# A change to a kernel

A Trainium2 kernel in raw Bass. Each change is traced through the code before it is run; then its result is given, and at the end why.

## The reference

~~~python
import numpy as np
import jax
import jax.numpy as jnp
def _softmax(x, axis=-1):
    return jax.nn.softmax(x, axis=axis)
def _gelu(x):
    return jax.nn.gelu(x, approximate=True)
def _silu(x):
    return jax.nn.silu(x)
def _sigmoid(x):
    return jax.nn.sigmoid(x)
def _layernorm(x, axis=-1, eps=1e-05):
    m = jnp.mean(x, axis=axis, keepdims=True)
    v = jnp.var(x, axis=axis, keepdims=True)
    return (x - m) / jnp.sqrt(v + eps)
def _scatter_add(tgt, idx, src, axis=0):
    return tgt.at[idx].add(src)
def _segment_sum(src, seg, n):
    return jax.ops.segment_sum(src, seg, n)
kernel_name = 'mk_macaron_d1_jaxref_r8_5de910'
def setup_inputs(seed: int=0):
    np.random.seed(seed)
    _w = jnp.asarray
    def _L0_attn_setup():
        import jax, jax.numpy as jnp
        import numpy as np
        BATCH, SEQ, D_MODEL, STATE_DIM = (8, 256, 128, 128)
        def _cayley_circulant_eigenvalues(a_params, n):
            half_n = n // 2
            a_full = jnp.zeros((n,), dtype=a_params.dtype)
            a_full = a_full.at[1:half_n].set(a_params[:half_n - 1])
            a_full = a_full.at[half_n + 1:].set(-a_params[:half_n - 1][::-1])
            omega = jnp.fft.fft(a_full).imag
            w2 = omega * omega
            denom = 1.0 + w2
            return ((1.0 - w2) / denom + 1j * (-2.0 * omega / denom)).astype(jnp.complex64)
        key = jax.random.key(seed)
        k1, k2, k3, k4 = jax.random.split(key, 4)
        u = jax.random.normal(k1, (BATCH, SEQ, D_MODEL), dtype=jnp.float32)
        a_params = jax.random.normal(k2, (STATE_DIM // 2,), dtype=jnp.float32) * 0.1
        B_w = jax.random.normal(k3, (STATE_DIM, D_MODEL), dtype=jnp.float32) / np.sqrt(D_MODEL).astype(np.float32)
        C_w = jax.random.normal(k4, (D_MODEL, STATE_DIM), dtype=jnp.float32) / np.sqrt(STATE_DIM).astype(np.float32)
        D = jnp.zeros((D_MODEL,), dtype=jnp.float32)
        return {'u': u, 'a_params': a_params, 'B_w': B_w, 'C_w': C_w, 'D': D}
    _L0_attn_in = _L0_attn_setup()
    def _L0_ffn_setup():
        import jax, jax.numpy as jnp
        import numpy as np
        B, S, D = (4, 256, 128)
        E = 8
        F = 512
        T = B * S
        CAP = 160
        key = jax.random.key(seed)
        k1, k2, k3, k4 = jax.random.split(key, 4)
        inputs = jax.random.normal(k1, (B, S, D), dtype=jnp.float32)
        gate_w = jax.random.normal(k2, (D, E), dtype=jnp.float32) / np.sqrt(D)
        w1 = jax.random.normal(k3, (E, D, F), dtype=jnp.float32) / np.sqrt(D)
        w2 = jax.random.normal(k4, (E, F, D), dtype=jnp.float32) / np.sqrt(F)
        return {'inputs': inputs, 'gate_w': gate_w, 'w1': w1, 'w2': w2}
    _L0_ffn_in = _L0_ffn_setup()
    _d = {'L0_attn_u': _L0_attn_in['u'], 'L0_attn_a_params': _L0_attn_in['a_params'], 'L0_attn_B_w': _L0_attn_in['B_w'], 'L0_attn_C_w': _L0_attn_in['C_w'], 'L0_attn_D': _L0_attn_in['D'], 'L0_ffn_gate_w': _L0_ffn_in['gate_w'], 'L0_ffn_w1': _L0_ffn_in['w1'], 'L0_ffn_w2': _L0_ffn_in['w2']}
    _x0 = _d['L0_attn_u']
    _d['L0_attn_u'] = jax.random.normal(jax.random.fold_in(jax.random.key(seed), 1), (8, 512, 128), dtype=_x0.dtype)
    del _x0
    return _d
def reference(L0_attn_u, L0_attn_a_params, L0_attn_B_w, L0_attn_C_w, L0_attn_D, L0_ffn_gate_w, L0_ffn_w1, L0_ffn_w2):
    def _L0_attn_ref(u, a_params, B_w, C_w, D):
        import jax, jax.numpy as jnp
        import numpy as np
        BATCH, SEQ, D_MODEL, STATE_DIM = (8, 256, 128, 128)
        def _cayley_circulant_eigenvalues(a_params, n):
            half_n = n // 2
            a_full = jnp.zeros((n,), dtype=a_params.dtype)
            a_full = a_full.at[1:half_n].set(a_params[:half_n - 1])
            a_full = a_full.at[half_n + 1:].set(-a_params[:half_n - 1][::-1])
            omega = jnp.fft.fft(a_full).imag
            w2 = omega * omega
            denom = 1.0 + w2
            return ((1.0 - w2) / denom + 1j * (-2.0 * omega / denom)).astype(jnp.complex64)
        n = B_w.shape[0]
        lambdas = _cayley_circulant_eigenvalues(a_params, n)
        Bu = jnp.einsum('bsd,nd->bsn', u, B_w)
        def step(h, bu_t):
            Wh = jnp.fft.ifft(lambdas * jnp.fft.fft(h.astype(jnp.float32))).real.astype(h.dtype)
            h_new = Wh + bu_t
            return (h_new, h_new)
        h0 = jnp.zeros((u.shape[0], n), dtype=u.dtype)
        _, hs = jax.lax.scan(step, h0, jnp.swapaxes(Bu, 0, 1))
        y = jnp.einsum('sbn,dn->bsd', hs, C_w) + D * u
        return y
    def _L0_ffn_ref(inputs, gate_w, w1, w2):
        import jax, jax.numpy as jnp
        import numpy as np
        B, S, D = (4, 256, 128)
        E = 8
        F = 512
        T = B * S
        CAP = 160
        tokens = inputs.reshape(-1, D)
        logits = tokens @ gate_w
        probs = jax.nn.softmax(logits, axis=-1)
        expert_idx = jnp.argmax(probs, axis=-1)
        mask1 = jax.nn.one_hot(expert_idx, E, dtype=tokens.dtype)
        pos = (jnp.cumsum(mask1, axis=0) - 1.0).astype(jnp.int32)
        sec_mask = mask1[:, :, None] * jax.nn.one_hot(pos, CAP, dtype=tokens.dtype)
        combine_weights = probs[:, :, None] * sec_mask
        expert_input = jnp.einsum('tec,td->ecd', sec_mask, tokens)
        h = jax.nn.relu(jnp.einsum('ecd,edf->ecf', expert_input, w1))
        expert_output = jnp.einsum('ecf,efd->ecd', h, w2)
        out = jnp.einsum('tec,ecd->td', combine_weights, expert_output)
        return out.reshape(inputs.shape)
    x = L0_attn_u
    x = x + 0.5 * _L0_ffn_ref(_layernorm(x, axis=-1), L0_ffn_gate_w, L0_ffn_w1, L0_ffn_w2)
    x = x + _L0_attn_ref(_layernorm(x, axis=-1), L0_attn_a_params, L0_attn_B_w, L0_attn_C_w, L0_attn_D)
    x = x + 0.5 * _L0_ffn_ref(_layernorm(x, axis=-1), L0_ffn_gate_w, L0_ffn_w1, L0_ffn_w2)
    return x
_drawn_inputs = setup_inputs
def setup_inputs(seed=0):
    import zlib
    import numpy as np
    out = dict(_drawn_inputs(seed))
    spreads = {'L0_attn_D': (0.0, 0.8)}
    factors = {}
    for name, (base, spread) in spreads.items():
        noise = np.random.default_rng([zlib.crc32(name.encode()), seed]).standard_normal(out[name].shape)
        drawn = base * np.exp(spread * noise) if base else spread * noise
        out[name] = jnp.asarray(drawn.astype(out[name].dtype))
    for name, factor in factors.items():
        out[name] = (out[name] * factor).astype(out[name].dtype)
    return out
~~~

## The kernel

This version passes the check below.

~~~python
import concourse.bass as bass
from concourse import mybir
from contextlib import ExitStack
def macaron_moe_ssm_kernel(nc, x_in, x_turned, a_params, b_w, c_w_turned, d_skip, gate_w, w1, w2, const_center, const_early, const_late, out):
    F32, F16, BF16, I32, U32 = (mybir.dt.float32, mybir.dt.float16, mybir.dt.bfloat16, mybir.dt.int32,
                                mybir.dt.uint32)
    ALU, ACT, AX = mybir.AluOpType, mybir.ActivationFunctionType, mybir.AxisListType.X
    NB, SEQ, D = x_in.shape
    E, _, F = w1.shape
    P = 128
    T = NB * SEQ
    TB = SEQ // P
    NT = T // P
    CAP = 160
    SLOTS = E * CAP
    NS = SLOTS // P
    FC = F // P
    HC = FC // 2
    Q = 32
    NQ = SLOTS // Q
    PIECES = [[(0, NB)], [(0, 3), (3, 6), (6, NB)]]
    HALF = NT // 2
    WARM_SLOTS, WARM_SSM = 9, 8
    SKIP = 2.0 * T
    EPS = 1e-5
    ctx = ExitStack()
    with ctx:
        def sb(name, shape, dt=F32):
            return ctx.enter_context(nc.sbuf_tensor(name, shape, dt))
        def sem(name):
            return ctx.enter_context(nc.semaphore(name))
        bank = [ctx.enter_context(nc.psum_tensor(f"bank{i}", [P, 512], F32)) for i in range(8)]
        center = sb("center", [P, P])
        ce = sb("ce", [P, const_early.shape[1]])
        cl = sb("cl", [P, const_late.shape[1]])
        at = [0]
        def part(n):
            at[0] += n
            return ce[:, at[0] - n:at[0]]
        ident, sines = part(P), part(P)
        tri_less_one, rev, iota_q, iota_nq, token1 = part(P), part(E), part(Q), part(NQ), part(NT)
        basis_in, basis_out, basis_turned = cl[:, 0:2 * P], cl[:, 2 * P:3 * P], cl[:, 3 * P:4 * P]
        tri_bf = sb("tri_bf", [P, P], BF16)
        rev_bf = sb("rev_bf", [P, E], BF16)
        token1_half = sb("token1_half", [P, NT], F16)
        quad_no = sb("quad_no", [P, NQ, NT], F16)
        place_no = sb("place_no", [P, Q, NT], F16)
        warm_in = sb("warm_in", [P, SEQ], BF16)
        ones_bf = sb("ones_bf", [P, P], BF16)
        restart = [[sb(f"restart{n}_{k}", [P, E, (b1 - b0) * TB], BF16) for k, (b0, b1) in enumerate(PIECES[n])]
                   for n in range(2)]
        eps = sb("eps", [P, 1])
        par = sb("par", [P // 2, 1])
        bw = sb("bw", [P, D])
        cwT = sb("cwT", [P, D])
        dsk = sb("dsk", [P, D])
        gate = sb("gate", [P, E])
        gate_c = sb("gate_c", [P, Q])
        w1s = sb("w1s", [P, E, F])
        w2s = sb("w2s", [P, E, FC, D])
        xt = sb("xt", [P, T])
        x1 = sb("x1", [P, NT, D])
        x2 = sb("x2", [P, NT, D])
        xT = sb("xT", [P, 2, SEQ])
        lgT = sb("lgT", [P, 2, SEQ])
        top = sb("top", [P, NT])
        is_top = sb("is_top", [P, NT, E], BF16)
        key = sb("key", [P, NT, E], BF16)
        top_key = sb("top_key", [P, NT])
        chosen = [[sb(f"chosen{n}_{k}", [P, E, (b1 - b0) * TB], BF16) for k, (b0, b1) in enumerate(PIECES[n])]
                  for n in range(2)]
        counted = [[sb(f"counted{n}_{k}", [P, E, (b1 - b0) * TB], BF16) for k, (b0, b1) in enumerate(PIECES[n])]
                   for n in range(2)]
        own_count = sb("own_count", [P, E, NT])
        count = sb("count", [P, NT])
        over = sb("over", [P, NT])
        slot_f = sb("slot_f", [P, NT])
        slot_i = sb("slot_i", [P, NT], I32)
        split_i = sb("split_i", [P, 2, NT], I32)
        split_f = sb("split_f", [P, 2, NT], F16)
        hot_place = sb("hot_place", [P, Q, NT], F16)
        hot_quad = sb("hot_quad", [P, NQ, NT], F16)
        hot_tok = sb("hot_tok", [P, NQ, NT], F16)
        found = sb("found", [Q, 2, NQ])
        unfilled = sb("unfilled", [Q, NQ])
        tok_lo = sb("tok_lo", [Q, NQ])
        tok_hi = sb("tok_hi", [Q, NQ])
        tok_f = sb("tok_f", [Q, NQ])
        tok = sb("tok", [P, NS], U32)
        xg = sb("xg", [P, NS, D])
        xc = sb("xc", [P, NS, D])
        xcT = sb("xcT", [P, SLOTS])
        gstat = sb("gstat", [P, NS, 6])
        gmv = sb("gmv", [P, NS, 2])
        gsd = sb("gsd", [P, NS])
        grs = sb("grs", [P, NS])
        lg = sb("lg", [P, NS, E])
        lgx = sb("lgx", [P, NS])
        pe_ = sb("prob_e", [P, NS, E])
        psm = sb("prob_sum", [P, NS])
        prc = sb("prob_rc", [P, NS])
        gscale = sb("gscale", [P, NS])
        hT = sb("hT", [P, 2, FC, CAP])
        eoT = sb("eoT", [P, SLOTS])
        xnew = sb("xnew", [P, NS, D])
        om = sb("om", [P, 4])
        ct = sb("ct", [P, SEQ + 1])
        st = sb("st", [P, SEQ + 1])
        tmp = sb("tmp", [P, 2, SEQ // 2])
        bt = sb("bt", [P, 2 * P])
        g1 = sb("g1", [P, D])
        g2 = sb("g2", [P, D])
        sstat = sb("sstat", [P, 2, TB, 6])
        smv = sb("smv", [P, 2, TB, 2])
        ssd = sb("ssd", [P, 2, TB])
        srs = sb("srs", [P, 2, TB])
        snb = sb("snb", [P, 2, TB])
        u = sb("u", [P, 2, TB, D])
        ud = sb("ud", [P, TB, D])
        w = sb("w", [P, 2, TB, D])
        uT = sb("uT", [P, 2, SEQ])
        vq = sb("vq", [P, SEQ])
        va = sb("va", [P, SEQ])
        vb = sb("vb", [P, SEQ])
        z = sb("z", [P, SEQ])
        zc = sb("zc", [P, 2, SEQ])
        zs = sb("zs", [P, 2, SEQ])
        x1_dram = nc.dram_tensor("x1_scratch", [T, D], F32, kind="Internal").ap()
        x_rows = x_in.rearrange("b s d -> (b s) d")
        out_rows = out.rearrange("b s d -> (b s) d")
        def tiles(rows, b):
            return rows[b * SEQ:(b + 1) * SEQ, :].rearrange("(c p) d -> p c d", p=P)
        eps_set, d_center = sem("eps_set"), sem("d_center")
        d_early, d_late, d_gate, d_par, d_bw, d_cw, d_dsk = (sem(f"d_{n}") for n in
                                                             ("early", "late", "gate", "par", "bw", "cw", "dsk"))
        d_w1 = [sem(f"d_w1_{i}") for i in range(2)]
        d_w2 = [sem(f"d_w2_{i}") for i in range(2)]
        d_xt = [sem(f"d_xt{b}") for b in range(NB)]
        d_x1 = [sem(f"d_x1_{b}") for b in range(NB)]
        d_fill = sem("d_fill")
        d_gather = [sem(f"d_gather{j}") for j in range(NS)]
        d_scatter = sem("d_scatter")
        d_out = sem("d_out")
        pool_set, pool_chain, dve_chain = sem("pool_set"), sem("pool_chain"), sem("dve_chain")
        set_ps, set_sb = sem("set_ps"), sem("set_sb")
        gate_ps, gate_sb, omega_ps, tables = sem("gate_ps"), sem("gate_sb"), sem("omega_ps"), sem("tables")
        xT_ps, xT_sb, logits = sem("xT_ps"), sem("xT_sb"), sem("logits")
        lgT_ps, lgT_sb = sem("lgT_ps"), sem("lgT_sb")
        def piece(n, k):
            return n * len(PIECES[0]) + k
        marked, ranked, rank_read, hot, placed, indexed = (sem(n) for n in ("marked", "ranked", "rank_read", "hot",
                                                                            "placed", "indexed"))
        centered, slotT_ps, slotT_sb, slot_logits = (sem(n) for n in ("centered", "slotT_ps", "slotT_sb", "slot_logits"))
        gvar, gsd_r, lg_r, pe_r = (sem(n) for n in ("gvar", "gsd_r", "lg_r", "pe_r"))
        h_ps, h_sb, eo_ps, eo_sb, row_ps, row_sb = (sem(n) for n in ("h_ps", "h_sb", "eo_ps", "eo_sb", "row_ps", "row_sb"))
        svar, ssd_r, snb_r, u_r, ud_r, w_r = (sem(n) for n in ("svar", "ssd_r", "snb_r", "u_r", "ud_r", "w_r"))
        uT_ps, uT_sb, v_ps, vq_sb, va_r, vb_r, z_r = (sem(n) for n in ("uT_ps", "uT_sb", "v_ps", "vq_sb", "va_r", "vb_r", "z_r"))
        zc_r, zs_r, y_ps, x2_r = (sem(n) for n in ("zc_r", "zs_r", "y_ps", "x2_r"))
        def experts_before(j):
            return -(-(j + 1) * P // CAP)
        def tiles_before(e):
            return -(-(e + 1) * CAP // P)
        pe_steps = [(s[0], int(s[1])) for s in
                    "i0 i1 u0 i2 u1 d0 i3 i4 l0 l1 l2 u2 i5 i6 d1 u3 l3 l4 i7 i8 d2 l5 l6 i9 u4 l7 l8 l9 d3".split()]
        dve_steps = [(s[0], int(s[1])) for s in "i0 i1 i2 i3 i4 i5 i6 d0 i7 i8 d1 i9 l0 d2 d3".split()]
        pe_out = dve_out = 0
        for e in range(4, E + 1):
            if e < E:
                pe_steps += [("u", e + 1)] * (e + 1 < E) + [("d", e)]
            while pe_out < NS and experts_before(pe_out) <= e:
                pe_steps.append(("o", pe_out))
                pe_out += 1
        for e in range(4, E + 1):
            while dve_out < NS and experts_before(dve_out) <= e:
                dve_steps.append(("o", dve_out))
                dve_out += 1
                if dve_out == 2:
                    dve_steps.append(("d", 4))
            if 4 < e < E:
                dve_steps.append(("d", e))
        block = ctx.enter_context(nc.Block())
        @block.sync
        def _(sp):
            for b in range(NB):
                sp.dma_start(xt[:, b * SEQ:(b + 1) * SEQ], x_turned[:, b * SEQ:(b + 1) * SEQ]).then_inc(d_xt[b], 16)
            for i in range(2):
                h = slice(i * E // 2, (i + 1) * E // 2)
                sp.dma_start(w1s[:, h, :], w1[h].rearrange("e d f -> d e f")).then_inc(d_w1[i], 16)
                for e in range(i * E // 2, (i + 1) * E // 2):
                    sp.dma_start(w2s[:, e, :, :], w2[e].rearrange("(c p) d -> p c d", p=P)).then_inc(d_w2[i], 16)
            sp.dma_start(x1_dram, x_rows).then_inc(d_fill, 16)
            sp.wait_ge(d_fill, 16)
            sp.wait_ge(d_scatter, 16 * NS)
            for b in range(NB):
                sp.dma_start(x1[:, b * TB:(b + 1) * TB, :], tiles(x1_dram, b)).then_inc(d_x1[b], 16)
            for b in range(NB):
                sp.wait_ge(x2_r, b + 1)
                sp.dma_start(tiles(out_rows, b), x2[:, b * TB:(b + 1) * TB, :]).then_inc(d_out, 16)
            sp.wait_ge(d_out, 16 * NB)
            sp.wait_ge(d_scatter, 16 * NS * 2)
        @block.gpsimd
        def _(pool):
            links = [0]
            def link(ins):
                links[0] += 1
                ins.then_inc(pool_chain, 1)
                pool.wait_ge(pool_chain, links[0])
            nc.gpsimd.memset(eps[:, :], EPS).then_inc(eps_set, 1)
            nc.gpsimd.memset(ones_bf[:, :], 1.0)
            nc.gpsimd.memset(warm_in[:, :], 1.0)
            for n in range(2):
                for mask in restart[n]:
                    link(nc.gpsimd.memset(mask[:, :, :], 1.0))
                    nc.gpsimd.memset(mask[:, :, 0:1], 0.0)
            pool.wait_ge(d_early, 16)
            nc.gpsimd.tensor_copy(rev_bf[:, :], rev)
            nc.gpsimd.tensor_copy(tri_bf[:, :], tri_less_one).then_inc(pool_set, 1)
            nc.gpsimd.tensor_copy(quad_no[:, :, :], iota_nq.unsqueeze(2).broadcast_to([P, NQ, NT]))
            nc.gpsimd.tensor_copy(place_no[:, :, :], iota_q.unsqueeze(2).broadcast_to([P, Q, NT]))
            nc.gpsimd.tensor_copy(token1_half[:, :], token1).then_inc(pool_set, 1)
            nc.gpsimd.memset(xg[:, :, :], 0.0).then_inc(pool_set, 1)
            def gather(n):
                pool.wait_ge(indexed, n + 1)
                pool.wait_ge(pool_set, 3)
                if n == 1:
                    pool.wait_ge(d_out, 16 * NB)
                    pool.wait_ge(row_sb, NS)
                for j in range(NS):
                    pool.indirect_dma_start(xg[:, j, :], None, (x_rows, out_rows)[n],
                                            bass.IndirectOffsetOnAxis(ap=tok[:, j:j + 1], axis=0),
                                            bounds_check=T - 1, oob_is_err=False).then_inc(d_gather[j], 16)
            def scatter(n):
                if n == 0:
                    pool.wait_ge(d_fill, 16)
                for j in range(NS):
                    pool.wait_ge(row_sb, n * NS + j + 1)
                    pool.indirect_dma_start((x1_dram, out_rows)[n],
                                            bass.IndirectOffsetOnAxis(ap=tok[:, j:j + 1], axis=0),
                                            xnew[:, j, :], None,
                                            bounds_check=T - 1, oob_is_err=False).then_inc(d_scatter, 16)
            gather(0)
            scatter(0)
            pool.wait_ge(d_dsk, 16)
            pool.wait_ge(tables, 1)
            def skip_product(b):
                pool.wait_ge(u_r, b + 1)
                if b >= 1:
                    pool.wait_ge(w_r, b)
                nc.gpsimd.tensor_tensor(ud[:, :, :], u[:, b % 2, :, :],
                                        dsk[:, :].unsqueeze(1).broadcast_to([P, TB, D]), ALU.mult).then_inc(ud_r, 1)
            def skip_sum(b):
                pool.wait_ge(ud_r, b + 1)
                if b >= 2:
                    pool.wait_ge(x2_r, b - 1)
                nc.gpsimd.tensor_tensor(w[:, b % 2, :, :], ud[:, :, :], x1[:, b * TB:(b + 1) * TB, :],
                                        ALU.add).then_inc(w_r, 1)
            def turn_back(b):
                pool.wait_ge(vq_sb, b + 1)
                if b >= 1:
                    pool.wait_ge(z_r, b)
                nc.gpsimd.tensor_tensor(vb[:, :], vq[:, :], st[:, 0:SEQ], ALU.mult).then_inc(vb_r, 1)
            def turn_forth(b):
                pool.wait_ge(z_r, b + 1)
                if b >= 2:
                    pool.wait_ge(y_ps, b - 1)
                nc.gpsimd.tensor_tensor(zs[:, b % 2, :], z[:, :], st[:, 0:SEQ], ALU.mult).then_inc(zs_r, 1)
            for i in range(-1, NB):
                if i >= 0:
                    turn_back(i)
                if i + 1 < NB:
                    skip_product(i + 1)
                if i >= 0:
                    turn_forth(i)
                if i + 1 < NB:
                    skip_sum(i + 1)
            gather(1)
            scatter(1)
        @block.scalar
        def _(act):
            act.dma_start(gate[:, :], gate_w).then_inc(d_gate, 16)
            act.dma_start(center[:, :], const_center).then_inc(d_center, 16)
            act.dma_start(ce[:, :], const_early).then_inc(d_early, 16)
            act.dma_start(par[:, :], a_params.rearrange("(n o) -> n o", o=1)).then_inc(d_par, 16)
            act.dma_start(bw[:, :], b_w).then_inc(d_bw, 16)
            act.dma_start(cwT[:, :], c_w_turned).then_inc(d_cw, 16)
            act.dma_start(dsk[:, :], d_skip.partition_broadcast(P)).then_inc(d_dsk, 16)
            act.dma_start(cl[:, :], const_late).then_inc(d_late, 16)
            act.wait_ge(eps_set, 1)
            nc.scalar.activation(gsd[:, 0:1], eps[:, 0:1], ACT.Sqrt)
            for k in range(2):
                act.wait_ge(lgT_ps, k + 1)
                nc.scalar.copy(lgT[:, k, :], bank[2 + k][:, :]).then_inc(lgT_sb, 1)
            act.wait_ge(set_ps, 1)
            nc.scalar.copy(g1[:, :], bank[4][:, 0:P])
            nc.scalar.copy(g2[:, :], bank[4][:, P:2 * P])
            nc.scalar.copy(bt[:, :], bank[6][:, 0:2 * P]).then_inc(tables, 1)
            def copy_xT(b):
                act.wait_ge(xT_ps, b + 1)
                if b >= 2:
                    act.wait_ge(logits, 2 + b - 1)
                nc.scalar.copy(xT[:, b % 2, :], bank[1][:, :]).then_inc(xT_sb, 1)
            def slots(n):
                def slot_in(j):
                    act.wait_ge(slotT_ps, n * NS + j + 1)
                    nc.scalar.copy(xcT[:, j * P:(j + 1) * P],
                                   bank[j % 2][:, 0:P]).then_inc(slotT_sb, 1)
                def relu(e):
                    for half in range(2):
                        act.wait_ge(h_ps, n * 2 * E + 2 * e + half + 1)
                        if e >= 2:
                            act.wait_ge(eo_ps, n * E + e - 1)
                        nc.scalar.activation(hT[:, e % 2, half * HC:(half + 1) * HC, :],
                                             bank[4 + half][:, 0:HC * CAP]
                                             .rearrange("p (c s) -> p c s", c=HC), ACT.Relu).then_inc(h_sb, 1)
                for kind, i in pe_steps:
                    if kind == "i":
                        slot_in(i)
                        if i == NS - 1:
                            act.wait_ge(gvar, n + 1)
                            nc.scalar.activation(gsd[:, :], gmv[:, :, 1], ACT.Sqrt, bias=eps[:, 0:1]).then_inc(gsd_r, 1)
                    elif kind == "u":
                        relu(i)
                        if i == 4:
                            act.wait_ge(lg_r, n + 1)
                            nc.scalar.activation(pe_[:, :, :], lg[:, :, :], ACT.Exp).then_inc(pe_r, 1)
            slots(0)
            def deviation(b):
                act.wait_ge(svar, b + 1)
                if b >= 2:
                    act.wait_ge(snb_r, b - 1)
                nc.scalar.activation(ssd[:, b % 2, :], smv[:, b % 2, :, 1], ACT.Sqrt, bias=eps[:, 0:1]).then_inc(ssd_r, 1)
            def normalise(b):
                act.wait_ge(snb_r, b + 1)
                if b >= 2:
                    act.wait_ge(ud_r, b - 1)
                    act.wait_ge(uT_ps, b - 1)
                for c in range(TB):
                    ins = nc.scalar.activation(u[:, b % 2, c, :], x1[:, b * TB + c, :], ACT.Identity,
                                               bias=snb[:, b % 2, c:c + 1], scale=srs[:, b % 2, c:c + 1])
                ins.then_inc(u_r, 1)
            for i in range(-2, NB + 2):
                if 0 <= i < NB:
                    act.wait_ge(v_ps, i + 1)
                    if i >= 1:
                        act.wait_ge(vb_r, i)
                    nc.scalar.copy(vq[:, :], bank[5][:, :]).then_inc(vq_sb, 1)
                if i + 2 < NB:
                    deviation(i + 2)
                if 0 <= i + 1 < NB:
                    act.wait_ge(uT_ps, i + 2)
                    if i >= 1:
                        act.wait_ge(v_ps, i)
                    nc.scalar.copy(uT[:, (i + 1) % 2, :], bank[0][:, :]).then_inc(uT_sb, 1)
                if i + 2 < NB:
                    normalise(i + 2)
                if 0 <= i - 1 < NB:
                    copy_xT(i - 1)
            slots(1)
        @block.vector
        def _(dve):
            links = [0]
            def link(ins):
                links[0] += 1
                ins.then_inc(dve_chain, 1)
                dve.wait_ge(dve_chain, links[0])
            V = nc.vector
            link(V.memset(gate_c[:, :], 0.0))
            dve.wait_ge(gate_ps, 1)
            V.tensor_copy(gate_c[:, 0:E], bank[5][:, 0:E]).then_inc(gate_sb, 1)
            dve.wait_ge(omega_ps, 1)
            link(V.tensor_copy(om[:, 0:1], bank[7][:, 0:1]))
            link(V.tensor_tensor(om[:, 1:2], om[:, 0:1], om[:, 0:1], ALU.mult))
            link(V.tensor_scalar(om[:, 2:3], om[:, 1:2], 1.0, None, ALU.add))
            link(V.reciprocal(om[:, 3:4], om[:, 2:3]))
            link(V.tensor_scalar(om[:, 2:3], om[:, 1:2], -1.0, 1.0, ALU.mult, ALU.add))
            V.memset(ct[:, 0:1], 1.0)
            V.memset(st[:, 0:1], 0.0)
            V.tensor_tensor(ct[:, 1:2], om[:, 2:3], om[:, 3:4], ALU.mult)
            link(V.scalar_tensor_tensor(st[:, 1:2], om[:, 0:1], -2.0, om[:, 3:4], ALU.mult, ALU.mult))
            def powers(first, last):
                for level in range(first, last):
                    m = 1 << level
                    V.tensor_scalar(tmp[:, 0, 0:m], st[:, 1:m + 1], st[:, m:m + 1], None, ALU.mult)
                    link(V.tensor_scalar(tmp[:, 1, 0:m], ct[:, 1:m + 1], st[:, m:m + 1], None, ALU.mult))
                    V.scalar_tensor_tensor(ct[:, m + 1:2 * m + 1], ct[:, 1:m + 1], ct[:, m:m + 1], tmp[:, 0, 0:m],
                                           ALU.mult, ALU.subtract)
                    link(V.scalar_tensor_tensor(st[:, m + 1:2 * m + 1], st[:, 1:m + 1], ct[:, m:m + 1],
                                                tmp[:, 1, 0:m], ALU.mult, ALU.add))
            def mark(n, k):
                b0, b1 = PIECES[n][k]
                wd = (b1 - b0) * TB
                ts = slice(b0 * TB, b1 * TB)
                def by_batch(a):
                    return a.rearrange("p (b c) e -> p b c e", c=TB)
                if n == 0:
                    half = NB // 2
                    groups = [(j * half * TB, bank[2 + j][:, 0:TB * half * Q]
                               .rearrange("p (c b q) -> p b c q", b=half, q=Q)[:, :, :, 0:E]) for j in range(2)]
                    dve.wait_ge(logits, 2)
                else:
                    groups = [(b0 * TB, by_batch(bank[2 + k % 2][:, 0:wd * E].rearrange("p (t e) -> p t e", e=E)))]
                    dve.wait_ge(logits, 2 + b1)
                for t0, lt in groups:
                    g = slice(t0, t0 + lt.shape[1] * TB)
                    ins = V.reduce_max(top[:, g].rearrange("p (b c) -> p b c", c=TB), lt, axis=AX)
                link(ins)
                for t0, lt in groups:
                    gw = lt.shape[1] * TB
                    g = slice(t0, t0 + gw)
                    ins = V.tensor_tensor(by_batch(is_top[:, g, :]), lt,
                                          by_batch(top[:, g].unsqueeze(2).broadcast_to([P, gw, E])), ALU.is_equal)
                link(ins)
                link(V.tensor_tensor(key[:, ts, :], is_top[:, ts, :],
                                     rev_bf[:, :].unsqueeze(1).broadcast_to([P, wd, E]), ALU.mult))
                link(V.reduce_max(top_key[:, ts], key[:, ts, :], axis=AX))
                link(V.tensor_tensor(chosen[n][k][:, :, :].rearrange("p e t -> p t e"), key[:, ts, :],
                                     top_key[:, ts].unsqueeze(2).broadcast_to([P, wd, E]), ALU.is_equal))
                V.tensor_tensor_scan(counted[n][k][:, :, :].rearrange("p e t -> p (e t)"),
                                     restart[n][k][:, :, :].rearrange("p e t -> p (e t)"),
                                     chosen[n][k][:, :, :].rearrange("p e t -> p (e t)"), 0.0,
                                     ALU.mult, ALU.add).then_inc(marked, 1)
            def make_hot(n, k):
                b0, b1 = PIECES[n][k]
                wd = (b1 - b0) * TB
                ts = slice(b0 * TB, b1 * TB)
                dve.wait_ge(ranked, piece(n, k) + 1)
                rank = bank[2 + k % 2][:, 0:wd * E].rearrange("p (e t) -> p e t", e=E)
                V.tensor_tensor(own_count[:, :, ts], rank, chosen[n][k][:, :, :], ALU.mult).then_inc(rank_read, 1)
                dve.wait_ge(rank_read, piece(n, k) + 1)
                link(V.reduce_sum(count[:, ts], own_count[:, :, ts].rearrange("p e t -> p t e"), axis=AX))
                V.tensor_scalar(over[:, ts], count[:, ts], CAP + 0.5, SKIP, ALU.is_gt, ALU.mult)
                link(V.scalar_tensor_tensor(slot_f[:, ts], top_key[:, ts], -float(CAP), count[:, ts], ALU.mult, ALU.add))
                link(V.scalar_tensor_tensor(slot_i[:, ts], slot_f[:, ts], float(SLOTS - 1), over[:, ts], ALU.add, ALU.add))
                V.tensor_scalar(split_i[:, 0, ts], slot_i[:, ts], Q - 1, None, ALU.bitwise_and)
                link(V.tensor_scalar(split_i[:, 1, ts], slot_i[:, ts], Q.bit_length() - 1, None, ALU.logical_shift_right))
                link(V.tensor_copy(split_f[:, :, ts], split_i[:, :, ts]))
                link(V.tensor_tensor(hot_quad[:, :, ts], split_f[:, 1, ts].unsqueeze(1).broadcast_to([P, NQ, wd]),
                                     quad_no[:, :, ts], ALU.is_equal))
                V.tensor_tensor(hot_place[:, :, ts], split_f[:, 0, ts].unsqueeze(1).broadcast_to([P, Q, wd]),
                                place_no[:, :, ts], ALU.is_equal)
                V.tensor_tensor(hot_tok[:, :, ts], hot_quad[:, :, ts],
                                token1_half[:, ts].unsqueeze(1).broadcast_to([P, NQ, wd]), ALU.mult).then_inc(hot, 1)
            def index(n):
                dve.wait_ge(placed, n + 1)
                link(V.tensor_copy(found[:, :, :], bank[7][0:Q, 0:2 * NQ].rearrange("p (a t) -> p a t", a=2)))
                V.tensor_tensor(tok_lo[:, :], found[:, 0, :], found[:, 1, :], ALU.add)
                link(V.tensor_scalar(tok_hi[:, :], found[:, 1, :], 0.5, float(HALF * P), ALU.is_gt, ALU.mult))
                V.tensor_scalar(unfilled[:, :], tok_lo[:, :], 0.5, SKIP, ALU.is_lt, ALU.mult)
                link(V.tensor_tensor(tok_f[:, :], tok_lo[:, :], tok_hi[:, :], ALU.add))
                if n == 1:
                    dve.wait_ge(d_scatter, 16 * NS)
                for r in range(P // Q):
                    ins = V.scalar_tensor_tensor(tok[r * Q:(r + 1) * Q, :], tok_f[:, r::P // Q], -1.0,
                                                 unfilled[:, r::P // Q], ALU.add, ALU.add)
                ins.then_inc(indexed, 1)
            def slots(n):
                def slot_in(j):
                    dve.wait_ge(d_gather[j], 16 * (n + 1))
                    link(V.bn_stats(gstat[:, j, :], xg[:, j, :]))
                    link(V.bn_aggr(gmv[:, j, :], gstat[:, j, :]))
                    ins = V.tensor_scalar(xc[:, j, :], xg[:, j, :], gmv[:, j, 0:1], None, ALU.subtract)
                    ins.then_inc(centered, 1)
                    if j == NS - 1:
                        V.memset(om[:, 0:1], 0.0).then_inc(gvar, 1)
                def half_prob():
                    dve.wait_ge(gsd_r, n + 1)
                    link(V.reciprocal(grs[:, :], gsd[:, :]))
                    dve.wait_ge(slot_logits, n + 1)
                    link(V.tensor_tensor(lg[:, :, :], bank[2][:, 0:NS * E].rearrange("p (t e) -> p t e", e=E),
                                         grs[:, :].unsqueeze(2).broadcast_to([P, NS, E]), ALU.mult))
                    link(V.reduce_max(lgx[:, :], lg[:, :, :], axis=AX))
                    V.tensor_tensor(lg[:, :, :], lg[:, :, :], lgx[:, :].unsqueeze(2).broadcast_to([P, NS, E]),
                                    ALU.subtract).then_inc(lg_r, 1)
                def half_prob_end():
                    dve.wait_ge(pe_r, n + 1)
                    link(V.reduce_sum(psm[:, :], pe_[:, :, :], axis=AX))
                    link(V.reciprocal(prc[:, :], psm[:, :]))
                    link(V.scalar_tensor_tensor(gscale[:, :], grs[:, :], 0.5, prc[:, :], ALU.mult, ALU.mult))
                ended = False
                for kind, i in dve_steps:
                    if kind == "i":
                        slot_in(i)
                    elif kind == "l":
                        half_prob()
                    elif kind == "d":
                        dve.wait_ge(eo_ps, n * E + i + 1)
                        V.tensor_copy(eoT[:, i * CAP:(i + 1) * CAP], bank[6 + i % 2][:, 0:CAP]).then_inc(eo_sb, 1)
                        if n == 0 and i < 3:
                            powers(6 + i, 7 + i)
                    else:
                        if not ended:
                            half_prob_end()
                            ended = True
                        dve.wait_ge(row_ps, n * NS + i + 1)
                        V.scalar_tensor_tensor(xnew[:, i, :], bank[2 + i % 2][:, 0:P],
                                               gscale[:, i:i + 1], xg[:, i, :], ALU.mult, ALU.add).then_inc(row_sb, 1)
            powers(0, 3)
            dve.wait_ge(pool_set, 2)
            for k in range(len(PIECES[0])):
                mark(0, k)
                make_hot(0, k)
            index(0)
            powers(3, 6)
            slots(0)
            def stats(b):
                dve.wait_ge(d_x1[b], 16)
                for c in range(TB):
                    ins = V.bn_stats(sstat[:, b % 2, c, :], x1[:, b * TB + c, :])
                link(ins)
                if b >= 2:
                    dve.wait_ge(ssd_r, b - 1)
                for c in range(TB):
                    ins = V.bn_aggr(smv[:, b % 2, c, :], sstat[:, b % 2, c, :])
                ins.then_inc(svar, 1)
            def shift(b):
                dve.wait_ge(svar, b + 1)
                dve.wait_ge(ssd_r, b + 1)
                if b >= 2:
                    dve.wait_ge(u_r, b - 1)
                link(V.reciprocal(srs[:, b % 2, :], ssd[:, b % 2, :]))
                V.scalar_tensor_tensor(snb[:, b % 2, :], smv[:, b % 2, :, 0], -1.0, srs[:, b % 2, :],
                                       ALU.mult, ALU.mult).then_inc(snb_r, 1)
            def add_back(b):
                dve.wait_ge(y_ps, b + 1)
                dve.wait_ge(w_r, b + 1)
                V.tensor_tensor(x2[:, b * TB:(b + 1) * TB, :], bank[6][:, :].rearrange("p (c d) -> p c d", c=TB),
                                w[:, b % 2, :, :], ALU.add).then_inc(x2_r, 1)
            for i in range(-2, NB + 1):
                if 0 <= i < NB:
                    dve.wait_ge(v_ps, i + 1)
                    V.tensor_tensor(va[:, :], bank[4][:, :], ct[:, 0:SEQ], ALU.mult).then_inc(va_r, 1)
                if i + 2 < NB:
                    stats(i + 2)
                if i >= 1:
                    add_back(i - 1)
                if i + 2 < NB:
                    shift(i + 2)
                if 0 <= i < NB:
                    dve.wait_ge(va_r, i + 1)
                    dve.wait_ge(vb_r, i + 1)
                    if i >= 1:
                        dve.wait_ge(zs_r, i)
                    V.tensor_tensor_scan(z[:, :], va[:, :], vb[:, :], 0.0, ALU.add, ALU.add).then_inc(z_r, 1)
                    dve.wait_ge(z_r, i + 1)
                    if i >= 2:
                        dve.wait_ge(y_ps, i - 1)
                    V.tensor_tensor(zc[:, i % 2, :], z[:, :], ct[:, 0:SEQ], ALU.mult).then_inc(zc_r, 1)
                for k, (_, b1) in enumerate(PIECES[1][:-1]):
                    if i == b1 + 1:
                        mark(1, k)
                    if i == b1 + 2:
                        make_hot(1, k)
            mark(1, len(PIECES[1]) - 1)
            make_hot(1, len(PIECES[1]) - 1)
            index(1)
            slots(1)
        @block.tensor
        def _(pe):
            M = nc.tensor.matmul
            pe.wait_ge(d_center, 16)
            pe.wait_ge(d_gate, 16)
            M(bank[5][:, 0:E], center[:, :], gate[:, :], start=True, stop=True).then_inc(gate_ps, 1)
            pe.wait_ge(gate_sb, 1)
            def keep_warm(n):
                for _ in range(n):
                    M(bank[4][:, :], ones_bf[:, :], warm_in[:, :], start=True, stop=True)
            def omega():
                pe.wait_ge(d_early, 16)
                pe.wait_ge(d_par, 16)
                M(bank[7][:, 0:1], sines[0:P // 2, :], par[:, :], start=True, stop=True).then_inc(omega_ps, 1)
            def turn_x2(b):
                pe.wait_ge(x2_r, b + 1)
                if b >= 1:
                    pe.wait_ge(xT_sb, b)
                for c in range(TB):
                    ins = nc.tensor.transpose(bank[1][:, c * P:(c + 1) * P], x2[:, b * TB + c, :], ident)
                ins.then_inc(xT_ps, 1)
            def gate_turned(k):
                for b in range(k * NB // 2, (k + 1) * NB // 2):
                    pe.wait_ge(d_xt[b], 16)
                    j = b - k * NB // 2
                    ins = M(bank[2 + k][j * Q:(j + 1) * Q, :], gate_c[:, :], xt[:, b * SEQ:(b + 1) * SEQ],
                            start=True, stop=True)
                ins.then_inc(lgT_ps, 1)
            def turn_logits(k):
                pe.wait_ge(lgT_sb, k + 1)
                for c in range(TB):
                    ins = nc.tensor.transpose(bank[2 + k][:, c * P:(c + 1) * P], lgT[:, k, c * P:(c + 1) * P], ident)
                ins.then_inc(logits, 1)
            def gate_x2(b):
                k = [b0 <= b < b1 for b0, b1 in PIECES[1]].index(True)
                pe.wait_ge(xT_sb, b + 1)
                if k >= 2 and b == PIECES[1][k][0]:
                    pe.wait_ge(rank_read, piece(1, k - 2) + 1)
                for c in range(TB):
                    t = (b - PIECES[1][k][0]) * TB + c
                    ins = M(bank[2 + k % 2][:, t * E:(t + 1) * E], xT[:, b % 2, c * P:(c + 1) * P], gate_c[:, 0:E],
                            start=True, stop=True)
                ins.then_inc(logits, 1)
            def rank(n, k):
                wd = (PIECES[n][k][1] - PIECES[n][k][0]) * TB
                pe.wait_ge(marked, piece(n, k) + 1)
                q = bank[2 + k % 2][:, 0:wd * E].rearrange("p (e t) -> p e t", e=E)
                for before in range(k):
                    last = (PIECES[n][before][1] - PIECES[n][before][0]) * TB - 1
                    M(q, ones_bf[:, :], counted[n][before][:, :, last:last + 1].broadcast_to([P, E, wd]),
                      start=(before == 0), stop=False)
                M(q, ones_bf[:, :], counted[n][k][:, :, :], start=(k == 0), stop=False)
                M(q, tri_bf[:, :], chosen[n][k][:, :, :], start=False, stop=True).then_inc(ranked, 1)
            def place(n, k):
                pe.wait_ge(hot, piece(n, k) + 1)
                for t in range(PIECES[n][k][0] * TB, PIECES[n][k][1] * TB):
                    h = t // HALF
                    ins = M(bank[7][0:Q, h * NQ:(h + 1) * NQ], hot_place[:, :, t], hot_tok[:, :, t],
                            start=(t % HALF == 0), stop=(t % HALF == HALF - 1))
                if k == len(PIECES[n]) - 1:
                    ins.then_inc(placed, 1)
            def slots(n):
                for kind, i in pe_steps:
                    if kind == "i":
                        pe.wait_ge(centered, n * NS + i + 1)
                        if i >= 2:
                            pe.wait_ge(slotT_sb, n * NS + i - 1)
                        nc.tensor.transpose(bank[i % 2][:, 0:P], xc[:, i, :], ident)\
                            .then_inc(slotT_ps, 1)
                    elif kind == "l":
                        pe.wait_ge(slotT_sb, n * NS + i + 1)
                        pe.wait_ge(indexed, n + 1)
                        ins = M(bank[2][:, i * E:(i + 1) * E], xcT[:, i * P:(i + 1) * P], gate[:, :], start=True, stop=True)
                        if i == NS - 1:
                            ins.then_inc(slot_logits, 1)
                    elif kind == "u":
                        if n == 0 and i % (E // 2) == 0:
                            pe.wait_ge(d_w1[i // (E // 2)], 16)
                        pe.wait_ge(slotT_sb, n * NS + tiles_before(i))
                        for half in range(2):
                            if i >= 1:
                                pe.wait_ge(h_sb, n * 2 * E + 2 * (i - 1) + half + 1)
                            for c in range(HC):
                                ch = half * HC + c
                                ins = M(bank[4 + half][:, c * CAP:(c + 1) * CAP],
                                        w1s[:, i, ch * P:(ch + 1) * P], xcT[:, i * CAP:(i + 1) * CAP],
                                        start=True, stop=True)
                            ins.then_inc(h_ps, 1)
                    elif kind == "d":
                        if n == 0 and i % (E // 2) == 0:
                            pe.wait_ge(d_w2[i // (E // 2)], 16 * (E // 2))
                        pe.wait_ge(h_sb, n * 2 * E + 2 * i + 2)
                        if i >= 2:
                            pe.wait_ge(eo_sb, n * E + i - 1)
                        for c in range(FC):
                            ins = M(bank[6 + i % 2][:, 0:CAP], w2s[:, i, c, :], hT[:, i % 2, c, :],
                                    start=(c == 0), stop=(c == FC - 1))
                        ins.then_inc(eo_ps, 1)
                    else:
                        pe.wait_ge(eo_sb, n * E + min(E, experts_before(i)))
                        if i == 0:
                            pe.wait_ge(lg_r, n + 1)
                        if i >= 2:
                            pe.wait_ge(row_sb, n * NS + i - 1)
                        nc.tensor.transpose(bank[2 + i % 2][:, 0:P], eoT[:, i * P:(i + 1) * P], ident)\
                            .then_inc(row_ps, 1)
            gate_turned(0)
            omega()
            gate_turned(1)
            turn_logits(0)
            turn_logits(1)
            pe.wait_ge(d_late, 16)
            pe.wait_ge(d_bw, 16)
            pe.wait_ge(d_cw, 16)
            M(bank[6][:, 0:2 * P], bw[:, :], basis_in, start=True, stop=True)
            M(bank[4][:, 0:P], basis_out, cwT[:, :], start=True, stop=True)
            M(bank[4][:, P:2 * P], basis_turned, cwT[:, :], start=True, stop=True).then_inc(set_ps, 1)
            pe.wait_ge(pool_set, 1)
            rank(0, 0)
            place(0, 0)
            pe.wait_ge(tables, 1)
            pe.wait_ge(indexed, 1)
            keep_warm(WARM_SLOTS)
            slots(0)
            def turn_u(b):
                pe.wait_ge(u_r, b + 1)
                if b >= 1:
                    pe.wait_ge(uT_sb, b)
                for c in range(TB):
                    ins = nc.tensor.transpose(bank[0][:, c * P:(c + 1) * P], u[:, b % 2, c, :], ident)
                ins.then_inc(uT_ps, 1)
            def read_out(b):
                pe.wait_ge(zc_r, b + 1)
                pe.wait_ge(zs_r, b + 1)
                if b >= 1:
                    pe.wait_ge(x2_r, b)
                for c in range(TB):
                    cs = slice(c * P, (c + 1) * P)
                    M(bank[6][:, cs], zc[:, b % 2, cs], g1[:, :], start=True, stop=False)
                    ins = M(bank[6][:, cs], zs[:, b % 2, cs], g2[:, :], start=False, stop=True)
                ins.then_inc(y_ps, 1)
            pe.wait_ge(row_sb, NS)
            pe.wait_ge(d_x1[0], 16)
            keep_warm(WARM_SSM)
            turn_u(0)
            for i in range(NB + 2):
                if i < NB:
                    pe.wait_ge(uT_sb, i + 1)
                    if i >= 1:
                        pe.wait_ge(va_r, i)
                        pe.wait_ge(vq_sb, i)
                    M(bank[4][:, :], bt[:, 0:P], uT[:, i % 2, :], start=True, stop=True)
                    M(bank[5][:, :], bt[:, P:2 * P], uT[:, i % 2, :], start=True, stop=True).then_inc(v_ps, 1)
                if i - 2 == NB - 2:
                    gate_x2(i - 2)
                if 0 <= i - 1 < NB:
                    read_out(i - 1)
                if i + 1 < NB:
                    turn_u(i + 1)
                for k, (_, b1) in enumerate(PIECES[1][:-1]):
                    if i == b1 + 2:
                        rank(1, k)
                    if i == b1 + 3 and b1 + 3 <= NB:
                        place(1, k)
                if 0 <= i - 2 < NB - 2 or i - 2 == NB - 1:
                    gate_x2(i - 2)
                if 0 <= i - 1 < NB:
                    turn_x2(i - 1)
            for k, (_, b1) in enumerate(PIECES[1][:-1]):
                if b1 + 3 > NB:
                    place(1, k)
            rank(1, len(PIECES[1]) - 1)
            place(1, len(PIECES[1]) - 1)
            pe.wait_ge(indexed, 2)
            keep_warm(WARM_SLOTS)
            slots(1)
def shape_constants(np, P, E, NQ, NT):
    n = np.arange(P)
    eye = np.eye(P)
    k = np.arange(P) % (P // 2)
    rows = np.arange(1, P + 1)
    sines = -2.0 * np.sin(2 * np.pi * ((rows[:, None] * k[None, :]) % P) / P)
    sines[P // 2 - 1:, :] = 0.0
    early = np.concatenate([
        eye, sines,
        (n[:, None] <= n[None, :]).astype(float) - 1.0,
        np.tile(E - np.arange(E), (P, 1)), np.tile(np.arange(32), (P, 1)), np.tile(np.arange(NQ), (P, 1)), (np.arange(NT)[None, :] % (NT // 2)) * P + n[:, None] + 1.0], axis=1)
    q = np.arange(P // 2)
    cos = np.cos(2 * np.pi * ((n[:, None] * q[None, :]) % P) / P)
    sin = np.sin(2 * np.pi * ((n[:, None] * q[None, :]) % P) / P)
    alt = (-1.0) ** n
    re_in, im_in = cos, -sin
    im_in[:, 0] = alt
    re_out, im_out = 2.0 / P * cos, -2.0 / P * sin
    re_out[:, 0], im_out[:, 0] = 1.0 / P, alt / P
    late = np.concatenate([re_in, im_in, im_in, -re_in, re_out, im_out, im_out, -re_out], axis=1)
    return (eye - 1.0 / P).astype(np.float32), early.astype(np.float32), late.astype(np.float32)
def kernel(**inputs):
    import numpy as np
    import concourse.bacc as bacc
    from concourse.bass_utils import run_bass_kernel_spmd
    ins = {n: np.ascontiguousarray(inputs[n]) for n in (
        "L0_attn_u", "L0_attn_a_params", "L0_attn_B_w", "L0_attn_C_w", "L0_attn_D", "L0_ffn_gate_w", "L0_ffn_w1", "L0_ffn_w2")}
    x = ins["L0_attn_u"]
    shape, n_experts = x.shape, ins["L0_ffn_w1"].shape[0]
    center, early, late = shape_constants(np, 128, n_experts, n_experts * 160 // 32, shape[0] * shape[1] // 128)
    arrays = {
        "x": x, "x_turned": np.ascontiguousarray(x.reshape(-1, shape[2]).T), "a_params": ins["L0_attn_a_params"],
        "b_w": ins["L0_attn_B_w"], "c_w_turned": np.ascontiguousarray(ins["L0_attn_C_w"].T), "d_skip": ins["L0_attn_D"],
        "gate_w": ins["L0_ffn_gate_w"], "w1": ins["L0_ffn_w1"], "w2": ins["L0_ffn_w2"],
        "const_center": center, "const_early": early, "const_late": late}
    nc = bacc.Bacc("TRN2", target_bir_lowering=False, num_devices=1)
    args = [nc.dram_tensor(n, a.shape, mybir.dt.from_np(a.dtype), kind="ExternalInput").ap()
            for n, a in arrays.items()]
    out = nc.dram_tensor("out", shape, mybir.dt.float32, kind="ExternalOutput").ap()
    macaron_moe_ssm_kernel(nc, *args, out)
    r = run_bass_kernel_spmd(nc, [arrays], core_ids=[0])
    return r.results[0]["out"]
~~~

## The check

Each version is built for the chip and then run in the instruction-level simulator with its race detector on. The run must end, and the outputs must be finite and agree with the reference within bounds. A version can fail by a data race, a semaphore race, a deadlock, NaN or inf, wrong values, a read of memory that it has not written, or a refusal by the build. The simulator fills memory that was never written with NaN and refuses most reads of bytes that still belong to an earlier tile.

## Change 1, to the kernel above

~~~diff
--- before.py
+++ after.py
@@ -317,7 +317,7 @@
                         slot_in(i)
                         if i == NS - 1:
                             act.wait_ge(gvar, n + 1)
-                            nc.scalar.activation(gsd[:, :], gmv[:, :, 1], ACT.Sqrt, bias=eps[:, 0:1]).then_inc(gsd_r, 1)
+                            nc.scalar.activation(gsd[:, :], gmv[:, :, 1], ACT.Ln, bias=eps[:, 0:1]).then_inc(gsd_r, 1)
                     elif kind == "u":
                         relu(i)
                         if i == 4:
@@ -328,7 +328,7 @@
                 act.wait_ge(svar, b + 1)
                 if b >= 2:
                     act.wait_ge(snb_r, b - 1)
-                nc.scalar.activation(ssd[:, b % 2, :], smv[:, b % 2, :, 1], ACT.Sqrt, bias=eps[:, 0:1]).then_inc(ssd_r, 1)
+                nc.scalar.activation(ssd[:, b % 2, :], smv[:, b % 2, :, 1], ACT.Ln, bias=eps[:, 0:1]).then_inc(ssd_r, 1)
             def normalise(b):
                 act.wait_ge(snb_r, b + 1)
                 if b >= 2:
~~~

### Trace

1. Hunk one, ACT `slots(n)`, branch `if i == NS - 1`: the function of the activation from `gmv[:, :, 1]` to `gsd[:, :]` goes from `ACT.Sqrt` to `ACT.Ln`; bias `eps[:, 0:1]`, shapes [128, 10], `act.wait_ge(gvar, n + 1)` and `.then_inc(gsd_r, 1)` stay. Hunk two, `deviation(b)`: the same swap from `smv[:, b % 2, :, 1]` to `ssd[:, b % 2, :]`, shape [128, 4]; waits on `svar` and `snb_r` and the increment of `ssd_r` stay. No bank, DMA, slot or index changes.

2. Is the new operand legal? The Trainium skill's page on ScalarE activations lists `Ln` among the functions, with out = func(scale * in + bias), and bias as a [128,1] per-partition operand. Both destinations and sources are fp32 SBUF, as before. `Ln` and `Sqrt` may live in different table sets, and `slots` also uses `Exp` and `Relu`; the same skill says a compiler pass puts a load before every activation that needs one, and the limit is 8 sets per NEFF. Three or four functions stay below that. The dummy `nc.scalar.activation(gsd[:, 0:1], eps[:, 0:1], ACT.Sqrt)` remains and only writes a column later overwritten. Legal.

3. Did synchronisation move? n=0: `gvar` reaches 1 after `slot_in(9)` on DVE, ACT writes `gsd`, `gsd_r` reaches 1, `half_prob` waits `gsd_r >= 1`. n=1: both are 2. `deviation` with b=0, b=4, b=7: waits `svar >= 1, 5, 8`, and for b=4 and 7 `snb_r >= 3, 6`; increments take `ssd_r` to 1, 5, 8, which `shift` awaits. All are the same counts as before, with the same producers and buffers. No new race and no new cycle follows from a function swap.

4. Who reads `gsd`, and what do they expect? `link(V.reciprocal(grs[:, :], gsd[:, :]))`. Then `lg` is the slot logits times `grs`, and `gscale` is `grs * 0.5 * prc`. The reference divides by `jnp.sqrt(v + eps)`, so `grs` must be 1/sqrt(var + eps). Is there a later half and an exponential, such as exp(-0.5 * ln)? The only `Exp` reads `lg` into `pe_`, the softmax; nothing rewrites `gsd` or `grs` between. So `grs` becomes 1/ln(var + eps).

5. Numbers for n=0. Rows of `L0_attn_u` hold 128 standard normals, variance near 1 with spread about 0.125. At var = 1.1: correct 0.953; now 1/0.0953 = 10.5. At var = 0.9: correct 1.054; now 1/(-0.105) = -9.5, with the sign turned, which also reverses the order of logits in the softmax. The row sum `bank[2 + i % 2] * gscale + xg` is thus off by about a factor of ten or more on most filled slots.

6. Does it turn to NaN or inf first? An unfilled slot in pass 0 has `xg` zero by the memset, variance 0, ln(1e-5) = -11.5, finite reciprocal -0.087. Variance is not negative, so `Ln` gets a positive argument. Inf needs var + eps equal to exactly 1 in fp32: about 4096 rows, density about 3 at 1, step about 1e-7, so roughly one chance in a thousand. `lg` is shifted by its own maximum `lgx`, so `Exp` sees at most 0 and `psm` is at least 1. Finite, barring that coincidence.

7. `ssd`: `shift` takes `V.reciprocal(srs, ssd)` and `snb = -mean * srs`; `normalise` forms u = x1 * srs + snb. All 4096 tokens pass here, including those no expert took. With the closest row at |ln| near 4e-5, u can reach about 1e5. `z` adds 512 rotated terms: large, still far from fp32 overflow. `x2` is then finite and far from the reference.

8. Pass 1: `mark` takes a maximum over finite logits, `key` and `chosen` yield one expert per token, and the counts stay integers. Token choice may differ from the reference, but `tok` stays within 0..4095 or beyond T and is skipped by `bounds_check=T - 1`. Variances of the altered rows are spread widely, and their logarithms are nonzero with overwhelming likelihood. No access out of bounds arises.

9. Forecast: the build and the schedule should go through unchanged. The certain fault is the missing square root at both changed places, met on every schedule in the comparison; an infinite reciprocal is a remote alternative. Finite wrong output is expected.

Verdict before the run: it gives wrong values (chance of passing: 2 in 100).

### Result

The version gave wrong values.

~~~text
output 0 (8, 512, 128): relative error 9.349e+02 (under 2e-2 is asked for); farthest at (0, 489, 81): -2175657.0 for 35.64955520629883
~~~

## Trying a fix

Steps 4 and 7 found this fault: reciprocals of bare logarithms reach `gscale` and `srs`. The relative error 9.349e+02 and the value -2175657.0 fit the small, sign-changing divisors of steps 5 and 7. An `Exp` of half the logarithm restores the deviation before its reciprocal.

~~~diff
--- before.py
+++ after.py
@@ -143,4 +143,5 @@
         d_out = sem("d_out")
         pool_set, pool_chain, dve_chain = sem("pool_set"), sem("pool_chain"), sem("dve_chain")
+        act_chain = sem("act_chain")
         set_ps, set_sb = sem("set_ps"), sem("set_sb")
         gate_ps, gate_sb, omega_ps, tables = sem("gate_ps"), sem("gate_sb"), sem("omega_ps"), sem("tables")
@@ -278,4 +279,9 @@
         @block.scalar
         def _(act):
+            links = [0]
+            def link(ins):
+                links[0] += 1
+                ins.then_inc(act_chain, 1)
+                act.wait_ge(act_chain, links[0])
             act.dma_start(gate[:, :], gate_w).then_inc(d_gate, 16)
             act.dma_start(center[:, :], const_center).then_inc(d_center, 16)
@@ -318,5 +324,6 @@
                         if i == NS - 1:
                             act.wait_ge(gvar, n + 1)
-                            nc.scalar.activation(gsd[:, :], gmv[:, :, 1], ACT.Ln, bias=eps[:, 0:1]).then_inc(gsd_r, 1)
+                            link(nc.scalar.activation(gsd[:, :], gmv[:, :, 1], ACT.Ln, bias=eps[:, 0:1]))
+                            nc.scalar.activation(gsd[:, :], gsd[:, :], ACT.Exp, scale=0.5).then_inc(gsd_r, 1)
                     elif kind == "u":
                         relu(i)
@@ -329,5 +336,6 @@
                 if b >= 2:
                     act.wait_ge(snb_r, b - 1)
-                nc.scalar.activation(ssd[:, b % 2, :], smv[:, b % 2, :, 1], ACT.Ln, bias=eps[:, 0:1]).then_inc(ssd_r, 1)
+                link(nc.scalar.activation(ssd[:, b % 2, :], smv[:, b % 2, :, 1], ACT.Ln, bias=eps[:, 0:1]))
+                nc.scalar.activation(ssd[:, b % 2, :], ssd[:, b % 2, :], ACT.Exp, scale=0.5).then_inc(ssd_r, 1)
             def normalise(b):
                 act.wait_ge(snb_r, b + 1)
~~~

`Exp` of half of ln(var + eps) is the square root, so both reciprocals get the old divisor. `act_chain` orders each in-place `Exp` after its `Ln`; it counts to 10, and `gsd_r` and `ssd_r` keep their counts while signalling the finished value. One semaphore is added and no buffer. The remaining risk is rounding in `Ln` and `Exp` that changes a close expert choice in the second pass; that weighs little. Chance of passing: 93 in 100.

The patched version passed the check.

The run confirms that `Exp` of half the logarithm restores the divisors at both changed places, which serve the reference's three layer norms, within the check's bounds; the patched version was not run on a chip. The patch cures the fault and keeps `Ln`. `act_chain` adds only the order that the in-place reads need, but ACT waits out each `Ln`. The first `ACT.Sqrt` on `gsd[:, 0:1]` stays, though no later activation uses `Sqrt`. No run tested either half alone.

## Why change 1 failed

The reference divides by `jnp.sqrt(v + eps)`, so whatever feeds the reciprocals into `grs` and `srs` must be that square root. The rule comes from the code and the reference. Before the change, `ACT.Sqrt` supplied the root directly; no wait or count protected the value.

A chip would be harmed too: the instruction asks for the wrong function, and the Trainium skill's ScalarE page has an ACTIVATE compute func(scale * in + bias) for the function named.

The trace in hindsight. The forecast was right. Step 4 decided it for `gsd` and step 7 for `ssd`.

One count is false. Step 2 says "Three or four functions", but the changed code names five through `ACT` (`Sqrt`, `Ln`, `Exp`, `Relu`, `Identity`), besides the copies. The limit of 8 counts sets, so the finding stands. Step 5 also puts the factor of ten on the whole row sum, but only the term multiplied by `gscale` grows by it; `xg` is added unscaled.

The first run gave wrong values rather than NaN or inf, as steps 6 and 7 expected. The farthest error is about 22 times step 7's estimate of `u` near 1e5, and no run shows `u` itself. The patched version supplies the exponential that step 4 looked for and did not find, with the factor 0.5 because the reciprocals stay.

To carry over. When the function of an activation is swapped, follow its output to each consumer and compare the composed formula with the reference; waits, shapes and legality can all stay sound while the formula breaks.
